# Rescheduling the last expert weight split and the layer-1 FFN remainders around the final row scatter and the start of the expert tiles

A Trainium2 kernel in raw Bass, reviewed for correctness before it was run.

## The reference

~~~python
import numpy as np
import jax
import jax.numpy as jnp
def _softmax(x, axis=-1):
    return jax.nn.softmax(x, axis=axis)
def _gelu(x):
    return jax.nn.gelu(x, approximate=True)
def _silu(x):
    return jax.nn.silu(x)
def _sigmoid(x):
    return jax.nn.sigmoid(x)
def _layernorm(x, axis=-1, eps=1e-05):
    m = jnp.mean(x, axis=axis, keepdims=True)
    v = jnp.var(x, axis=axis, keepdims=True)
    return (x - m) / jnp.sqrt(v + eps)
def _scatter_add(tgt, idx, src, axis=0):
    return tgt.at[idx].add(src)
def _segment_sum(src, seg, n):
    return jax.ops.segment_sum(src, seg, n)
kernel_name = 'mk_adaln_d2_jaxref_r8_f9ac0c'
def setup_inputs(seed: int=0):
    np.random.seed(seed)
    _w = jnp.asarray
    def _L0_attn_setup():
        import jax, jax.numpy as jnp
        import numpy as np
        D_MODEL = 128
        D_K = 128
        LN_EPS = 1e-05
        key = jax.random.key(seed)
        k1, k2, k3 = jax.random.split(key, 3)
        B, N = (4, 1024)
        J = jax.random.normal(k1, (B, N, D_MODEL), dtype=jnp.float32)
        s = 1.0 / np.sqrt(D_MODEL)
        W_Q = jax.random.uniform(k2, (D_K, D_MODEL), jnp.float32, -s, s)
        W_K = jax.random.uniform(k3, (D_K, D_MODEL), jnp.float32, -s, s)
        gamma = jnp.ones((D_MODEL,), jnp.float32)
        beta = jnp.zeros((D_MODEL,), jnp.float32)
        return {'J': J, 'W_Q': W_Q, 'W_K': W_K, 'gamma': gamma, 'beta': beta}
    _L0_attn_in = _L0_attn_setup()
    def _L0_ffn_setup():
        import jax, jax.numpy as jnp
        import numpy as np
        NUM_EXPERTS = 8
        TOP_K = 2
        D = 128
        H = 4 * D
        B, S = (4, 256)
        key = jax.random.key(seed)
        ks = jax.random.split(key, 8)
        s = 0.02
        return {'x': jax.random.normal(ks[0], (B, S, D), dtype=jnp.float32), 'gate_w': jax.random.normal(ks[1], (NUM_EXPERTS, D), dtype=jnp.float32) * s, 'gate_b': jnp.zeros((NUM_EXPERTS,), dtype=jnp.float32), 'w1': jax.random.normal(ks[2], (NUM_EXPERTS, D, H), dtype=jnp.float32) * s, 'b1': jnp.zeros((NUM_EXPERTS, H), dtype=jnp.float32), 'w2': jax.random.normal(ks[3], (NUM_EXPERTS, H, D), dtype=jnp.float32) * s, 'b2': jnp.zeros((NUM_EXPERTS, D), dtype=jnp.float32)}
    _L0_ffn_in = _L0_ffn_setup()
    _L0_c = _w((lambda *s: np.random.randn(*s).astype(np.float32) * 0.05)(4, 128))
    _L0_wmod = _w((lambda *s: np.random.randn(*s).astype(np.float32) * 0.05)(128, 6 * 128) * 128 ** (-0.5))
    def _L1_attn_setup():
        import jax, jax.numpy as jnp
        import numpy as np
        HEADS = 16
        DIM_HEAD = 64
        ANCHORS = 64
        DIM = 128
        INNER = HEADS * DIM_HEAD
        SCALE = DIM_HEAD ** (-0.5)
        key = jax.random.key(seed)
        ks = jax.random.split(key, 5)
        b, n = (8, 512)
        x = jax.random.normal(ks[0], (b, n, DIM), dtype=jnp.float32)
        W_emb = jax.random.normal(ks[1], (2 * INNER, DIM), dtype=jnp.float32) * DIM ** (-0.5)
        W_anchor = jax.random.normal(ks[2], (ANCHORS, DIM_HEAD), dtype=jnp.float32) * DIM_HEAD ** (-0.5)
        W_out = jax.random.normal(ks[3], (DIM, INNER), dtype=jnp.float32) * INNER ** (-0.5)
        b_out = jnp.zeros((DIM,), dtype=jnp.float32)
        return {'x': x, 'W_emb': W_emb, 'W_anchor': W_anchor, 'W_out': W_out, 'b_out': b_out}
    _L1_attn_in = _L1_attn_setup()
    def _L1_ffn_setup():
        import jax, jax.numpy as jnp
        import numpy as np
        D_IN, D_HID = (128, 512)
        def _ternary(key, shape):
            return jax.random.randint(key, shape, -1, 2).astype(jnp.float32)
        def _tlin(x, w, s):
            return jnp.einsum('bsi,oi->bso', x, w) * s
        key = jax.random.key(seed)
        ks = jax.random.split(key, 12)
        inv = lambda fan: 1.0 / np.sqrt(fan).astype(np.float32)
        return {'x': jax.random.normal(ks[0], (4, 256, D_IN), dtype=jnp.float32), 'w1_w': _ternary(ks[1], (D_HID, D_IN)), 'w1_s': jax.random.uniform(ks[2], (D_HID,), dtype=jnp.float32) * inv(D_IN), 'w2_w': _ternary(ks[3], (D_HID, D_IN)), 'w2_s': jax.random.uniform(ks[4], (D_HID,), dtype=jnp.float32) * inv(D_IN), 'h1_w': _ternary(ks[5], (D_HID, D_HID)), 'h1_s': jax.random.uniform(ks[6], (D_HID,), dtype=jnp.float32) * inv(D_HID), 'h2_w': _ternary(ks[7], (D_HID, D_HID)), 'h2_s': jax.random.uniform(ks[8], (D_HID,), dtype=jnp.float32) * inv(D_HID), 'w3_w': _ternary(ks[9], (D_IN, D_HID)), 'w3_s': jax.random.uniform(ks[10], (D_IN,), dtype=jnp.float32) * inv(D_HID)}
    _L1_ffn_in = _L1_ffn_setup()
    _L1_c = _w((lambda *s: np.random.randn(*s).astype(np.float32) * 0.05)(4, 128))
    _L1_wmod = _w((lambda *s: np.random.randn(*s).astype(np.float32) * 0.05)(128, 6 * 128) * 128 ** (-0.5))
    _d = {'L0_attn_J': _L0_attn_in['J'], 'L0_attn_W_Q': _L0_attn_in['W_Q'], 'L0_attn_W_K': _L0_attn_in['W_K'], 'L0_attn_gamma': _L0_attn_in['gamma'], 'L0_attn_beta': _L0_attn_in['beta'], 'L0_ffn_gate_w': _L0_ffn_in['gate_w'], 'L0_ffn_gate_b': _L0_ffn_in['gate_b'], 'L0_ffn_w1': _L0_ffn_in['w1'], 'L0_ffn_b1': _L0_ffn_in['b1'], 'L0_ffn_w2': _L0_ffn_in['w2'], 'L0_ffn_b2': _L0_ffn_in['b2'], 'L0_c': _L0_c, 'L0_wmod': _L0_wmod, 'L1_attn_W_emb': _L1_attn_in['W_emb'], 'L1_attn_W_anchor': _L1_attn_in['W_anchor'], 'L1_attn_W_out': _L1_attn_in['W_out'], 'L1_attn_b_out': _L1_attn_in['b_out'], 'L1_ffn_w1_w': _L1_ffn_in['w1_w'], 'L1_ffn_w1_s': _L1_ffn_in['w1_s'], 'L1_ffn_w2_w': _L1_ffn_in['w2_w'], 'L1_ffn_w2_s': _L1_ffn_in['w2_s'], 'L1_ffn_h1_w': _L1_ffn_in['h1_w'], 'L1_ffn_h1_s': _L1_ffn_in['h1_s'], 'L1_ffn_h2_w': _L1_ffn_in['h2_w'], 'L1_ffn_h2_s': _L1_ffn_in['h2_s'], 'L1_ffn_w3_w': _L1_ffn_in['w3_w'], 'L1_ffn_w3_s': _L1_ffn_in['w3_s'], 'L1_c': _L1_c, 'L1_wmod': _L1_wmod}
    _x0 = _d['L0_attn_J']
    _d['L0_attn_J'] = jax.random.normal(jax.random.fold_in(jax.random.key(seed), 1), (4, 1024, 128), dtype=_x0.dtype)
    del _x0
    return _d
def reference(L0_attn_J, L0_attn_W_Q, L0_attn_W_K, L0_attn_gamma, L0_attn_beta, L0_ffn_gate_w, L0_ffn_gate_b, L0_ffn_w1, L0_ffn_b1, L0_ffn_w2, L0_ffn_b2, L0_c, L0_wmod, L1_attn_W_emb, L1_attn_W_anchor, L1_attn_W_out, L1_attn_b_out, L1_ffn_w1_w, L1_ffn_w1_s, L1_ffn_w2_w, L1_ffn_w2_s, L1_ffn_h1_w, L1_ffn_h1_s, L1_ffn_h2_w, L1_ffn_h2_s, L1_ffn_w3_w, L1_ffn_w3_s, L1_c, L1_wmod):
    def _L0_attn_ref(J, W_Q, W_K, gamma, beta):
        import jax, jax.numpy as jnp
        import numpy as np
        D_MODEL = 128
        D_K = 128
        LN_EPS = 1e-05
        Q = jnp.einsum('bnd,kd->bnk', J, W_Q)
        K = jnp.einsum('bnd,kd->bnk', J, W_K)
        M = jnp.einsum('bnk,bnd->bkd', K, J)
        J_new = jnp.einsum('bnk,bkd->bnd', Q, M) / jnp.sqrt(jnp.float32(D_K)) + J
        mu = jnp.mean(J_new, axis=-1, keepdims=True)
        var = jnp.mean(jnp.square(J_new - mu), axis=-1, keepdims=True)
        return (J_new - mu) * jax.lax.rsqrt(var + LN_EPS) * gamma + beta
    def _L0_ffn_ref(x, gate_w, gate_b, w1, b1, w2, b2):
        import jax, jax.numpy as jnp
        import numpy as np
        NUM_EXPERTS = 8
        TOP_K = 2
        D = 128
        H = 4 * D
        B, S = (4, 256)
        orig_shape = x.shape
        xf = x.reshape(-1, orig_shape[-1])
        gates = xf @ gate_w.T + gate_b
        weights, indices = jax.lax.top_k(gates, TOP_K)
        weights = jax.nn.softmax(weights, axis=-1)
        out = jnp.zeros_like(xf)
        for e in range(NUM_EXPERTS):
            w_e = jnp.sum(weights * (indices == e), axis=-1, keepdims=True)
            h = jax.nn.gelu(xf @ w1[e] + b1[e], approximate=False)
            out = out + w_e * (h @ w2[e] + b2[e])
        return out.reshape(orig_shape)
    def _L1_attn_ref(x, W_emb, W_anchor, W_out, b_out):
        import jax, jax.numpy as jnp
        import numpy as np
        HEADS = 16
        DIM_HEAD = 64
        ANCHORS = 64
        DIM = 128
        INNER = HEADS * DIM_HEAD
        SCALE = DIM_HEAD ** (-0.5)
        b, n, _ = x.shape
        emb = x @ W_emb.T
        qk, v = jnp.split(emb, 2, axis=-1)
        qk = qk.reshape(b, n, HEADS, DIM_HEAD).transpose(0, 2, 1, 3)
        v = v.reshape(b, n, HEADS, DIM_HEAD).transpose(0, 2, 1, 3)
        anchor_B = qk @ W_anchor.T * SCALE
        attn = jax.nn.softmax(anchor_B, axis=-1)
        s = jnp.sum(attn, axis=-2)
        recip = s ** (-1.0)
        recip = jnp.where(jnp.isinf(recip), 0.0, recip)
        out = jnp.einsum('bhna,bhnd->bhad', attn, v)
        out = recip[..., None] * out
        out = jnp.einsum('bhna,bhad->bhnd', attn, out)
        out = out.transpose(0, 2, 1, 3).reshape(b, n, INNER)
        return out @ W_out.T + b_out
    def _L1_ffn_ref(x, w1_w, w1_s, w2_w, w2_s, h1_w, h1_s, h2_w, h2_s, w3_w, w3_s):
        import jax, jax.numpy as jnp
        import numpy as np
        D_IN, D_HID = (128, 512)
        def _ternary(key, shape):
            return jax.random.randint(key, shape, -1, 2).astype(jnp.float32)
        def _tlin(x, w, s):
            return jnp.einsum('bsi,oi->bso', x, w) * s
        h = jax.nn.silu(_tlin(x, w1_w, w1_s)) * _tlin(x, w2_w, w2_s)
        h = jax.nn.gelu(_tlin(h, h1_w, h1_s), approximate=False)
        h = jax.nn.gelu(_tlin(h, h2_w, h2_s), approximate=False)
        return _tlin(h, w3_w, w3_s)
    x = L0_attn_J
    mod = (_silu(L0_c) @ L0_wmod).reshape(L0_c.shape[0], 6, 1, -1)
    sa, ca, ga, sb, cb, gb = (mod[:, 0], mod[:, 1], mod[:, 2], mod[:, 3], mod[:, 4], mod[:, 5])
    ga = (2 * (ga >= 0) - 1) * jnp.maximum(jnp.abs(ga), 0.25)
    gb = (2 * (gb >= 0) - 1) * jnp.maximum(jnp.abs(gb), 0.25)
    h = _layernorm(x, axis=-1) * (1 + ca) + sa
    x = x + ga * _L0_attn_ref(h, L0_attn_W_Q, L0_attn_W_K, L0_attn_gamma, L0_attn_beta)
    h = _layernorm(x, axis=-1) * (1 + cb) + sb
    x = x + gb * _L0_ffn_ref(h, L0_ffn_gate_w, L0_ffn_gate_b, L0_ffn_w1, L0_ffn_b1, L0_ffn_w2, L0_ffn_b2)
    mod = (_silu(L1_c) @ L1_wmod).reshape(L1_c.shape[0], 6, 1, -1)
    sa, ca, ga, sb, cb, gb = (mod[:, 0], mod[:, 1], mod[:, 2], mod[:, 3], mod[:, 4], mod[:, 5])
    ga = (2 * (ga >= 0) - 1) * jnp.maximum(jnp.abs(ga), 0.25)
    gb = (2 * (gb >= 0) - 1) * jnp.maximum(jnp.abs(gb), 0.25)
    h = _layernorm(x, axis=-1) * (1 + ca) + sa
    x = x + ga * _L1_attn_ref(h, L1_attn_W_emb, L1_attn_W_anchor, L1_attn_W_out, L1_attn_b_out)
    h = _layernorm(x, axis=-1) * (1 + cb) + sb
    x = x + gb * _L1_ffn_ref(h, L1_ffn_w1_w, L1_ffn_w1_s, L1_ffn_w2_w, L1_ffn_w2_s, L1_ffn_h1_w, L1_ffn_h1_s, L1_ffn_h2_w, L1_ffn_h2_s, L1_ffn_w3_w, L1_ffn_w3_s)
    return x
_drawn_inputs = setup_inputs
def setup_inputs(seed=0):
    import zlib
    import numpy as np
    out = dict(_drawn_inputs(seed))
    spreads = {'L0_attn_gamma': (1.0, 0.2),
     'L0_attn_beta': (0.0, 0.1),
     'L0_ffn_gate_b': (0.0, 0.1),
     'L0_ffn_b1': (0.0, 0.1),
     'L0_ffn_b2': (0.0, 0.1),
     'L1_attn_b_out': (0.0, 0.1)}
    factors = {}
    for name, (base, spread) in spreads.items():
        noise = np.random.default_rng([zlib.crc32(name.encode()), seed]).standard_normal(out[name].shape)
        drawn = base * np.exp(spread * noise) if base else spread * noise
        out[name] = jnp.asarray(drawn.astype(out[name].dtype))
    for name, factor in factors.items():
        out[name] = (out[name] * factor).astype(out[name].dtype)
    return out
~~~

## The kernel before

This version passed the check below.

Parts that the change does not touch are left out, as marked.

~~~python
import itertools
from contextlib import ExitStack
import concourse.bass as bass
from concourse import mybir
ALU = mybir.AluOpType
ACT = mybir.ActivationFunctionType
F32 = mybir.dt.float32
F32R = mybir.dt.float32r
I32 = mybir.dt.int32
U32 = mybir.dt.uint32
X = mybir.AxisListType.X
B, N, D = 4, 1024, 128
T = N // 128
G, GT = 2, 4
GW = GT * 128
E, HC = 8, 4
H, DH, A = 16, 64, 64
AC = H * A // 128
EPS = 1e-5
ACT_HI = (0, 2)
TOP_K = 2
REGION = B * N + GW
HW = GW // 2
WIDE, HALVES = B * N * TOP_K // GW, E - 1
NT = WIDE + HALVES
TILE_ORDER = [16, 0, 1, 17, 2, 3, 4, 18, 5, 6, 7, 19, 8, 9, 10, 20, 11, 12, 13, 21, 14, 15, 22]
DUMMY = E * REGION
LATE_LOADS = 10
REST_FROM = 4
NCOL = 9
C1A0, SA0, C1B0, SB0, GA1, GABO, C1B1, SB1, GBS3 = range(NCOL)
NROW = 5
R_GG, R_GBETA, R_GB0, R_C1A1, R_SA1 = range(NROW)
TINY = 2.938737e-39
TAKEN = -3.0e38
ROOT_BITS = 1597463007.0
PREP_STEPS, MAIN_STEPS = 12, 84
# ... lines 38 to 82 left out
def build(nc, ins, out):
    ctx = ExitStack()
    with ctx:
        def sb(name, shape, dt=F32):
            return ctx.enter_context(nc.sbuf_tensor(name, shape, dt))
        def sem(name):
            return ctx.enter_context(nc.semaphore(name))
# ... lines 90 to 116 left out
        unit = sb("unit", [128, NT])
        wgt = sb("wgt", [128, B, TOP_K, T])
        pos = sb("pos", [128, B, TOP_K, T], I32)
        xbase = sb("xbase", [128, NT], I32)
        ypos = sb("ypos", [128, B, TOP_K, T], I32)
        expert = sb("expert", [128, NT], I32)
        padrow = sb("padrow", [128, E], I32)
# ... lines 124 to 134 left out
        LNS = ("L0a", "L0i", "L0b", "L1a", "L1b")
# ... lines 136 to 145 left out
        best = sb("best", [128, 4, T])
        chosen = sb("chosen", [128, B, TOP_K, T, E])
        place = sb("place", [128, TOP_K, T, E])
        rank = sb("rank", [128, T, E])
        posf = sb("posf", [128, B, TOP_K, T])
        sel = sb("sel", [128, T, E], F32R)
        tot = sb("tot", [128, E], F32R)
# ... lines 153 to 171 left out
        parts = [at(f"parts{i}", 24 * i + 8, [128, 2, 2, 2, 512], F32R) for i in range(2)]
        ffn_raw = at("ffn_raw", 0, [128, 5632])
        w_emb = at("w_emb", 48, [128, H * 128])
        w_oa = at("w_oa", 94, [128, H, 128])
# ... lines 176 to 200 left out
        yT = at("yT", 90, [128, 2, GW])
        moved = at("moved", 64, [128, B * TOP_K * T, E])
        movedf = at("movedf", 66, [128, B * TOP_K * T])
        mseg = at("mseg", 67, [128, 8, 2 * E])
        mten = at("mten", 68, [128, 8, NT])
# ... lines 206 to 213 left out
        xb = at("xb", 72, [128, 2, T, 128])
        yb = at("yb", 80, [128, TOP_K, T, 128])
        ps = ctx.enter_context(nc.psum_tensor("ps", [128, 8, 512], F32))
        scratch = nc.dram_tensor("rows_by_batch", (B, NROW * 128), F32, kind="Internal").ap()
        wsplit = nc.dram_tensor("w_split", (E, 128, 2048), F32, kind="Internal").ap()
        disp = nc.dram_tensor("rows_by_expert", (DUMMY + GW, 128), F32, kind="Internal").ap()
        ydisp = nc.dram_tensor("y_by_expert", ((2 * WIDE + HALVES) * HW, 128), F32, kind="Internal").ap()
# ... lines 221 to 227 left out
        w_stored = [sem(f"w_stored{q}") for q in range(2)]
        scattered = [sem(f"scattered{b}") for b in range(2)]
        u_pool, u_silu = sem("consts_made"), sem("silu_made")
        pe_setup = Once(sem("pe_setup"), ["cols0", "raw0", "raw1", "ww", "rows", "cols", "rest"])
# ... lines 232 to 235 left out
        pool_lo = Once(sem("pool_lo"), [(0, i) for i in range(2)])
        f_hi, f_lo = Once(sem("f_hi"), range(4)), sem("f_lo")
        u_emb, u_anch, u_anch_hi, u_vout = (sem(n) for n in ("emb_made", "anch_made", "anch_hi", "vout_made"))
        pe_zT, pe_h0 = Once(sem("pe_zT"), bgs), Once(sem("pe_h0"), bgs)
# ... lines 240 to 250 left out
        POOL_ROOTS = {"L0a": 4, "L0i": 2, "L0b": 1}
# ... lines 252 to 324 left out
        REST_PARTS = [(fab, 0), (fh1, 0), (fh1, 1024), (fh2, 0), (fh2, 1024), (fy, 0)]
        HT_BANKS = (6, 7, 0, 0)
# ... lines 327 to 329 left out
        def all_gathered(s, b):
            return gathered[s], 16 * TOP_K * (len(span(s, 0)) + GT * b)
        sets = {(0, "ab"): 0, (0, "h1"): 1, (1, "ab"): 0, (0, "h2"): 2, (1, "h1"): 1, (1, "h2"): 0}
        set_free = {(0, "ab"): (pe_fin, ("O", 1)), (0, "h1"): (pe_fin, ("O", 1)),
# ... lines 334 to 336 left out
        FFN_BANKS = 6
# ... lines 338 to 347 left out
        GATES, RANKS, COUNTS = slice(0, T * E), slice(T * E, 2 * T * E), slice(2 * T * E, 2 * T * E + E)
        L1_PARTS = [(fab, 0, 1024), (fh1, 1024, 2048), (fh2, 3072, 2048), (fy, 5120, 512)]
        def hset(s):
            return hid[:, s] if s < 2 else hidc[:, 0]
# ... lines 352 to 359 left out
        def _(sp):
# ... lines 361 to 392 left out
            for q in range(4):
# ... lines 394 to 398 left out
                if q == 2:
                    sp.wait_ge(*second_use(w_stored, 2, 16))
                    load(ffn_raw[:, :], ins["ffn"], l_ffn)
            sp.wait_ge(dve_meta, 1)
            sp.nop(nofuse=True)
# ... lines 404 to 418 left out
            def store_y(j):
                sp.wait_ge(*md_y.done(j))
                n, at_ = width(j) // 128, first_row(j)
                load(ydisp[at_:at_ + n * 128, :].rearrange("(p i) d -> p i d", i=n), ysb[:, j % 2, 0:n], y_stored[j % 2])
            for q in (2, 3):
                sp.wait_ge(*second_use(w_stored, q, 16))
# ... lines 425 to 429 left out
            for b in (B - 2, B - 1):
                sp.wait_ge(*second_use(scattered, b, TOP_K * T * 16))
            tile_rows(0)
            weights(1, 0)
# ... lines 434 to 465 left out
        def _(pool):
# ... lines 467 to 487 left out
            def scatter(b, part):
                pool.wait_ge(*act_h1.done((b, 1)))
                pool.wait_ge(*dve_pos.done(b))
                for t in part:
                    for k in range(TOP_K):
                        gp.indirect_dma_start(disp, bass.IndirectOffsetOnAxis(pos[:, b, k, t:t + 1].bitcast(U32), 0),
                                              h1[:, b % 2, t, :], None).then_inc(scattered[b % 2], 16)
            done = [0]
            def settled(ins_):
# ... lines 497 to 520 left out
            for i in range(2):
                gp.tensor_tensor(parts[0][:, :, i, 1, :], raw[0][:, i], f(parts[0][:, :, i, 0, :]), ALU.subtract)\
                    .then_inc(*pool_lo.raise_((0, i)))
            rstd("L0i", 1)
# ... lines 525 to 550 left out
            pool.wait_ge(y_stored[1], 16 * (NT // 2))
            places = [(t, k) for t in ts for k in range(TOP_K)]
            gather(0, places[0:8])
            prepared(0, 0)
# ... lines 555 to 596 left out
        def _(act):
# ... lines 598 to 604 left out
            def from_psum(bank, dst, ev, job, func=ACT.Copy, n=GW, **kw):
                sc.activation(dst, ps[:, bank, 0:n], func, **kw).then_inc(*ev.raise_(job))
            def expert_hi(q):
                act.wait_ge(*second_use(l_w, q, 32))
                if q >= 2:
# ... lines 610 to 641 left out
                copy(gs[:, :], ps[:, 1, 0:128]).then_inc(*act_gs.raise_(b))
            def h1T_out(b, g):
                act.wait_ge(*pe_zbT.done((b, g)))
                if b >= 2:
                    act.wait_ge(*pe_gate.done(b - 2))
                    act.wait_ge(*pe_h1.done((b - 2, 1)))
                from_psum(half_bank(g), h1T[:, b % 2, g, :], act_h1T, (b, g), ACT.Identity, scale=col(C1B0, b), bias=col(SB0, b))
            def h1_out(b, g):
                act.wait_ge(*pe_h1.done((b, g)))
                if b == 0:
                    act.wait_ge(l_scr, 2 * 16)
                if b >= 2:
                    act.wait_ge(*second_use(scattered, b - 2, TOP_K * T * 16))
                from_psum(half_bank(g), h1[:, b % 2, g * GT:(g + 1) * GT, :].rearrange("p t d -> p (t d)"), act_h1, (b, g))
            def tanh(b):
                act.wait_ge(*dve_gap.done(b))
                if b:
                    act.wait_ge(*dve_w.done(b - 1))
                sc.activation(th[:, :], gap[:, :], ACT.Tanh, scale=0.5).then_inc(*act_th.raise_(b))
            def raw_out(l):
                act.wait_ge(*pe_setup.done(f"raw{l}"))
                for j in range(2):
                    last = copy(mod[0:B, l, 3 * j:3 * j + 3, :].rearrange("p j d -> p (j d)"), ps[0:B, 2 + 2 * l + j, 0:384])
                last.then_inc(*act_raw.raise_(l))
            act.wait_ge(l_mod, 32)
            sc.activation(silu[:, :], silu[:, :], ACT.Silu).then_inc(u_silu, 1)
            act.wait_ge(u_pool, 5)
            load_table(ACT.Tanh)
            def first_half(b):
                for g in gs2:
                    h0T_out(b, g)
                for g in gs2:
                    h0_out(b, g)
                gram_out(b)
            raw_out(0)
            z_made(0)
            raw_out(1)
            act.wait_ge(*dve_setup.done("modt0"))
            first_half(0)
            expert_hi(0)
            z_made(1)
            first_half(1)
            z_made(2)
            act.wait_ge(*dve_setup.done("modt"))
            for b in bs:
                zb_made(b)
                for g in gs2:
                    h1T_out(b, g)
                for g in gs2:
                    h1_out(b, g)
                if b == 0:
                    z_made(3)
                tanh(b)
                if b + 2 < B:
                    first_half(b + 2)
                if b < B - 1:
                    expert_hi(b + 1)
            act.wait_ge(l_ffn, 16)
            for i, (w, at_, n) in enumerate(L1_PARTS):
                copy(w[:, 0, :], ffn_raw[:, at_:at_ + n]).then_inc(*f_hi.raise_(i))
            def x_hi(j):
                act.wait_ge(*mp_x.done(j))
                if j >= 2:
                    act.wait_ge(*mp_f.done((j - 2, HC - 1)))
                n = width(j)
                from_psum(0, hT[:, j % 2, 0, 0:n], ma_hi, j, n=n)
            def gelu(j, c):
                act.wait_ge(*mp_f.done((j, c)))
                if j:
                    act.wait_ge(*md_split.done((j - 1, c)))
                n, bias = width(j), b1sel[:, TILE_ORDER[j], c:c + 1]
                if c in ACT_HI:
                    if j >= 2:
                        act.wait_ge(*mp_s.done(j - 2))
                    sc.activation(ring[:, c, 0:n], ps[:, 2 + c, 0:n], ACT.Gelu, bias=bias)
                    from_psum(2 + c, hid[:, j % 2, c, 0, 0:n], ma_gelu, (j, c), ACT.Gelu, n, bias=bias)
                else:
                    from_psum(2 + c, ring[:, c, 0:n], ma_gelu, (j, c), ACT.Gelu, n, bias=bias)
            def y_out(j):
                act.wait_ge(*mp_s.done(j))
                if j >= 2:
                    act.wait_ge(*mp_y.done(j - 2))
                n, q = width(j), TILE_ORDER[j]
                from_psum(6 + j % 2, yT[:, j % 2, 0:n], ma_y, j, ACT.Identity, n, bias=b2sel[:, q:q + 1], scale=1.0)
            load_table(ACT.Gelu)
            act.wait_ge(f_lo, 4)
            act.wait_ge(dve_meta, 1)
            x_hi(0)
            for j in range(NT + 2):
                if j >= 2:
                    y_out(j - 2)
                for c in cs:
                    if j < NT:
                        gelu(j, c)
                    if c == 2 and j + 1 < NT:
                        x_hi(j + 1)
            def gates_scaled(b, s):
                act.wait_ge(*all_gathered(s, b))
                for t in span(s, b):
                    last = sc.activation(yb[:, 0, t, :], yb[:, 0, t, :], ACT.Copy, scale=wgt[:, b, 0, t:t + 1])
                last.then_inc(*act_y0.raise_(s))
            def hT_attn(b, s):
                bank, g, tok = hT_place(s, b)
                act.wait_ge(*pe_h2T.now(s, b))
                act.wait_ge(*pe_logits.before(T - 1, b))
                from_psum(bank, hTa[:, 0, g, tok], act_hT, s, n=128 * len(span(s, b)))
            def attnT_out(t, b):
                if t == 0:
                    act.wait_ge(*pe_ffn.before((1, "y"), b))
                for h in range(2):
                    act.wait_ge(*pe_attnT.now((t, h), b))
                    copy(attnT[:, 4 * h:4 * h + 4, t * 128:(t + 1) * 128],
                         ps[:, h, :].rearrange("p (k n) -> p k n", k=4)).then_inc(*act_attnT.raise_((t, h)))
            def hidden(g, part, b, midway=None):
                dst = hset(sets[g, part])
                def rounded_product(c):
                    if c == 0:
                        act.wait_ge(*set_free[g, part][0].now(set_free[g, part][1], b))
                    act.wait_ge(*dve_prod.now((g, c), b))
                    copy(dst[:, c, 0, :], ring[:, 2 * (c % 2) + 1, :]).then_inc(*act_hi.raise_((g, c)))
                for c in cs:
                    act.wait_ge(*pe_ffn.now((g, "a" if part == "ab" else part, c), b))
                    if part == "ab":
                        if c >= 2:
                            act.wait_ge(*dve_prod.now((g, c - 2), b))
                        else:
                            act.wait_ge(*(dve_split.now((0, "h1", 2 * c), b) if g else pe_fin.now(("C", 3), b)))
                        sc.activation(ring[:, 2 * (c % 2), :], ps[:, ffn_bank(g, "a", c), :], ACT.Silu,
                                      scale=fs[:, c:c + 1]).then_inc(*act_ffn.raise_((g, part, c)))
                        if c:
                            rounded_product(c - 1)
                        if c == HC - 1:
                            rounded_product(c)
                    else:
                        act.wait_ge(*dve_split.now({(0, "h1"): (0, "ab", 2 + c // 2), (0, "h2"): (1, "ab", 2 + c // 2),
                                                    (1, "h1"): (0, "h2", c), (1, "h2"): (1, "h1", c)}[g, part], b))
                        s = HC * (2 if part == "h1" else 3) + c
                        if c in ACT_HI:
                            if c == 0 and (g, part) in set_free:
                                act.wait_ge(*set_free[g, part][0].now(set_free[g, part][1], b))
                            sc.activation(ring[:, c, :], ps[:, ffn_bank(g, part, c), :], ACT.Gelu, scale=fs[:, s:s + 1])
                            sc.activation(dst[:, c, 0, :], ps[:, ffn_bank(g, part, c), :], ACT.Gelu, scale=fs[:, s:s + 1])\
                                .then_inc(*act_ffn.raise_((g, part, c)))
                        else:
# ... lines 786 to 874 left out
        def _(dve):
# ... lines 876 to 887 left out
            def tile_stats(own, srcs, to=stats):
                for i, s in enumerate(srcs):
                    last = v.bn_stats(to[:, i, :], s)
                settle_alone(own, last)
            def aggregated(own, k, at_, n, of=stats):
                for i in range(n):
                    last = v.bn_aggr(mv[k][:, at_ + i, :], of[:, i, :])
                settle(own, last)
                return v.tensor_scalar(ve[k][:, at_:at_ + n], mv[k][:, at_:at_ + n, 1], EPS, None, ALU.add)
            def norm_stats(own, k, at_, srcs):
                tile_stats(own, srcs)
                return aggregated(own, k, at_, len(srcs))
            def split(own, dst_hi, dst_lo, src, ev, job):
                settle(own, v.tensor_copy(dst_hi, src))
                v.tensor_tensor(dst_lo, src, f(dst_hi), ALU.subtract).then_inc(*ev.raise_(job))
            def over_e(ap):
                return ap.unsqueeze(2).broadcast_to([128, T, E])
# ... lines 905 to 920 left out
            def half_normalized(k, dst, job):
                for t in range(GT):
                    last = v.tensor_scalar(dst[:, 0, t, :], xa[:, 0, t, :], mv[k][:, t, 0:1], rs[k][:, 0, t:t + 1],
                                           ALU.subtract, ALU.mult)
                last.then_inc(*dve_z.raise_(job))
            def beta(b):
# ... lines 927 to 982 left out
            def choose(b):
# ... lines 984 to 988 left out
                for k, src in enumerate((gt, g2)):
# ... lines 990 to 993 left out
                    if k == 0:
                        settle(own, v.scalar_tensor_tensor(g2[:, :, :], chosen[:, b, 0], TAKEN, gt[:, :, :], ALU.mult, ALU.add))
                        settle(own, v.tensor_reduce(best[:, 2, :], g2[:, :, :], X, ALU.max))
                        if b:
                            dve.wait_ge(*act_th.done(b - 1))
                        v.tensor_tensor(gap[:, :], best[:, 0, :], best[:, 2, :], ALU.subtract).then_inc(*dve_gap.raise_(b))
                v.tensor_tensor(sel[:, :, :], chosen[:, b, 0], chosen[:, b, 1], ALU.add).then_inc(*dve_sel.raise_(b))
                dve.wait_ge(*dve_sel.done(b))
# ... lines 1002 to 1009 left out
            def positions(b):
# ... lines 1011 to 1015 left out
                settle(own, v.tensor_tensor(place[:, :, :, :], chosen[:, b],
                                            rank[:, :, :].unsqueeze(1).broadcast_to([128, TOP_K, T, E]), ALU.mult))
                settle(own, v.tensor_reduce(posf[:, b], place[:, :, :, :], X, ALU.add))
                v.tensor_copy(pos[:, b], posf[:, b]).then_inc(*dve_pos.raise_(b))
            SIZE, START, SHIFT, WIDE_AT, HALF_AT, PAST = 0, 1, 2, 3, 4, 5
            wide, half = slice(0, E), slice(E, 2 * E)
            def plan_tiles():
# ... lines 1023 to 1025 left out
                settle(own, v.tensor_copy(size[:, half], ps[:, 6, COUNTS]))
                v.tensor_scalar(size[:, wide], size[:, half], float(HW), None, ALU.subtract)
                settle_alone(own, v.tensor_tensor(padrow[:, :], size[:, half], erow[:, :], ALU.add))
                settle(own, v.tensor_tensor(mcmp[:, :, 0:E], size.unsqueeze(2).broadcast_to([128, 2 * E, E]),
                                            thr[:, :].unsqueeze(1).broadcast_to([128, 2 * E, E]), ALU.is_gt))
                settle(own, v.tensor_reduce(size, mcmp[:, :, 0:E], X, ALU.add))
                settle(own, v.tensor_tensor(size[:, half], size[:, half], size[:, wide], ALU.subtract))
                settle(own, v.tensor_tensor(mcmp[:, :, :], size.unsqueeze(1).broadcast_to([128, 2 * E, 2 * E]),
                                            upto[:, :, :], ALU.mult))
                ends, past = mseg[:, 6, :], mseg[:, PAST, 0:1]
                settle(own, v.tensor_reduce(ends, mcmp[:, :, :], X, ALU.add))
                settle(own, v.tensor_scalar(past, ends[:, E - 1:E], float(WIDE), float(WIDE), ALU.max, ALU.subtract))
                j_, at_, which = jv[:, 0:NT], mten[:, 0, :], mten[:, 1, :]
                settle(own, v.scalar_tensor_tensor(at_, j_, past, unit[:, :], ALU.subtract, ALU.max))
                settle(own, v.tensor_tensor(ended[:, :, :], over_j(ends, 2 * E),
                                            at_.unsqueeze(2).broadcast_to([128, NT, 2 * E]), ALU.is_le))
                settle(own, v.tensor_reduce(which, ended[:, :, :], X, ALU.add))
                settle(own, v.tensor_tensor(start, ends, size, ALU.subtract))
                v.tensor_copy(shift[:, wide], start[:, wide])
                settle(own, v.tensor_tensor(shift[:, half], start[:, half], size[:, wide], ALU.subtract))
                settle(own, v.scalar_tensor_tensor(shift.rearrange("p (a e) -> p a e", a=2),
                                                   shift.rearrange("p (a e) -> p a e", a=2), -float(GW),
# ... lines 1048 to 1053 left out
                settle(own, v.tensor_reduce(mten[:, 4, :], ended_at[:, :, :], X, ALU.add))
                settle(own, v.scalar_tensor_tensor(mten[:, 5, :], at_, float(GW), mten[:, 4, :], ALU.mult, ALU.add))
                settle(own, v.tensor_tensor(mten[:, 5, :], mten[:, 5, :], mten[:, 2, :], ALU.add))
                settle(own, v.tensor_tensor(mten[:, 3, :], which, mten[:, 3, :], ALU.subtract))
                v.tensor_scalar(mten[:, 5, :], mten[:, 5, :], float(DUMMY), None, ALU.min)
                settle(own, v.tensor_scalar(mten[:, 3, :], mten[:, 3, :], E - 1.0, None, ALU.min))
# ... lines 1060 to 1069 left out
            def y_positions():
                own = "rows"
                size, start, shift = mseg[:, SIZE, :], mseg[:, START, :], mseg[:, SHIFT, :]
                past, n = mseg[:, PAST, 0:1], B * TOP_K * T
                begin, step, from_, halves = mseg[:, WIDE_AT, wide], mseg[:, WIDE_AT, half], mseg[:, HALF_AT, wide], mseg[:, HALF_AT, half]
                settle(own, v.scalar_tensor_tensor(from_, size[:, wide], float(GW), erow[:, :], ALU.mult, ALU.add))
                settle(own, v.tensor_scalar(begin, start[:, half], past, float(WIDE), ALU.add, ALU.add))
                settle(own, v.scalar_tensor_tensor(halves, start[:, half], 2.0, begin, ALU.mult, ALU.min))
                settle(own, v.scalar_tensor_tensor(halves, halves, float(HW), from_, ALU.mult, ALU.subtract))
                settle(own, v.tensor_tensor(step, halves, shift[:, wide], ALU.add))
                posn = posf[:, :, :, :].rearrange("p b k t -> p (b k t)")
# ... lines 1081 to 1084 left out
                settle(own, v.tensor_tensor(moved[:, :, :], moved[:, :, :], over_n(step), ALU.mult))
                settle(own, v.tensor_tensor(moved[:, :, :], moved[:, :, :], over_n(shift[:, wide]), ALU.subtract))
                settle(own, v.tensor_tensor(moved[:, :, :], moved[:, :, :],
                                            chosen[:, :, :, :, :].rearrange("p b k t e -> p (b k t) e"), ALU.mult))
# ... lines 1089 to 1091 left out
            def remainders(q, i):
                dve.wait_ge(*w_hi.done(q))
                v.tensor_tensor(parts[q % 2][:, :, i, 1, :], raw[q % 2][:, i], f(parts[q % 2][:, :, i, 0, :]),
                                ALU.subtract).then_inc(*w_lo.raise_((q, i)))
            first_stats(0)
            first_sums(0)
# ... lines 1098 to 1122 left out
            dve.wait_ge(pool_rows, 1)
            v.tensor_copy(r_[:, R_GB0, :], mod[0:B, 0, 5, :]).then_inc(*dve_setup.raise_("rows1"))
            dve.wait_ge(*pe_setup.done("rows"))
            v.tensor_copy(first_rows[:, :, :].rearrange("p r d -> p (r d)"), ps[:, 6, 0:256])\
                .then_inc(*dve_setup.raise_("rows"))
            dve.wait_ge(*dve_setup.done("rows"))
            centred(0)
            norm_ready("L0a", 1)
            beta(0)
            inner_stats(0)
            first_sums(2, next_stats)
            residual_1(0)
            minus_mean("L0a", 2)
            second_stats(0)
            centred(1)
            dve.wait_ge(l_small, 8 * 16)
            dve.wait_ge(*pe_setup.done("cols"))
            pt = ps[:, 6, 0:6 * B].rearrange("p (j b) -> p b j", b=B)
            v.tensor_copy(modt[:, :, C1B0:GA1 + 1], pt[:, :, 0:3])
            v.tensor_scalar(modt[:, :, GABO], pt[:, :, 2], bout[:, :], None, ALU.mult)
            v.tensor_copy(modt[:, :, C1B1:SB1 + 1], pt[:, :, 3:5])
            v.tensor_scalar(modt[:, :, GBS3], pt[:, :, 5], fs[:, 4 * HC:4 * HC + 1], None, ALU.mult).then_inc(*dve_setup.raise_("modt"))
            settle("setup", v.tensor_copy(jv[:, :], ps[:, 6, 128:160]))
            norm_ready("L0b", 0)
            half_normalized("L0b", zb, "zb")
            v.tensor_scalar(order[:, :], jv[:, 0:E], -1.0, float(E), ALU.mult, ALU.add)
            v.tensor_scalar(erow[:, :], jv[:, 0:E], float(REGION), None, ALU.mult)
            v.tensor_scalar(tot[:, :], jv[:, 0:E], 0.0, None, ALU.mult).then_inc(*dve_setup.raise_("jv"))
            inner_stats(1)
            first_stats(3)
            first_sums(3)
            dve.wait_ge(*dve_setup.done("jv"))
            def both(q):
                for i in range(2):
                    remainders(q, i)
            choose(0)
            minus_mean("L0a", 3)
            residual_1(1, (0,))
            positions(0)
            residual_1(1, (1,))
            second_stats(1)
            norm_ready("L0b", 1)
            v.tensor_scalar(thr[:, :], jv[:, 0:E], float(GW), None, ALU.mult)
            settle("setup", v.tensor_scalar(unit[:, :], jv[:, 0:NT], 0.5, WIDE / 2.0, ALU.mult, ALU.add))
            v.tensor_tensor(unit[:, :], unit[:, :], jv[:, 0:NT], ALU.min)
            settle("setup", v.tensor_tensor(upto[:, :, :], jv[:, 0:2 * E].unsqueeze(1).broadcast_to([128, 2 * E, 2 * E]),
                                            jv[:, 0:2 * E].unsqueeze(2).broadcast_to([128, 2 * E, 2 * E]), ALU.is_le))
            for b in range(1, B):
                totals(b - 1)
                weights(b - 1)
                if b + 1 < B:
                    centred(b + 1)
                    beta(b + 1)
                    inner_stats(b + 1)
                    inverse_root("L0i", b + 1)
                for q in ((), (1,), (2, 3))[b - 1]:
                    both(q)
                choose(b)
                if b + 1 < B:
                    residual_1(b + 1)
                positions(b)
                if b + 1 < B:
                    second_stats(b + 1)
                    norm_ready("L0b", b + 1)
            totals(B - 1)
            weights(B - 1)
            plan_tiles()
            y_positions()
            v.tensor_copy(onehot[:, :], oh_f[:, :])
            v.memset(f(m32[:, :, :]), 0.0)
            for i in range(4):
                w, at_, n = L1_PARTS[i]
                dve.wait_ge(*f_hi.done(i))
                v.tensor_tensor(w[:, 1, :], ffn_raw[:, at_:at_ + n], f(w[:, 0, :]), ALU.subtract).then_inc(f_lo, 1)
            def x_lo(j):
                dve.wait_ge(*ma_hi.done(j))
                n = width(j)
                v.tensor_tensor(hT[:, j % 2, 1, 0:n], ps[:, 0, 0:n], f(hT[:, j % 2, 0, 0:n]), ALU.subtract)\
                    .then_inc(*md_lo.raise_(j))
            def split_expert(j, c):
                dve.wait_ge(*ma_gelu.done((j, c)))
                if j >= 2 and c == 0:
                    dve.wait_ge(*mp_s.done(j - 2))
                n = width(j)
                hi, lo = hid[:, j % 2, c, 0, 0:n], hid[:, j % 2, c, 1, 0:n]
                if c in ACT_HI:
                    v.tensor_tensor(lo, ring[:, c, 0:n], f(hi), ALU.subtract).then_inc(*md_split.raise_((j, c)))
                else:
                    split("experts", hi, lo, ring[:, c, 0:n], md_split, (j, c))
            def y_rows(j):
                dve.wait_ge(*mp_y.done(j))
                if j >= 2:
                    dve.wait_ge(*loaded(y_stored, j - 2))
                n = width(j)
                v.tensor_copy(ysb[:, j % 2].rearrange("p t d -> p (t d)")[:, 0:n], ps[:, 1, 0:n]).then_inc(*md_y.raise_(j))
            def rests(i):
                w, at_ = REST_PARTS[i]
                if i == 0:
                    dve.wait_ge(f_lo, 4)
                v.tensor_reduce(rest[:, i:i + 1], f(w[:, 1, at_:at_ + min(1024, w.shape[2] - at_)]), X, ALU.max,
                                apply_absolute_value=True).then_inc(u_rest, 1)
            x_lo(0)
            for j in range(NT + 2):
                for c in cs:
                    if j < NT:
                        split_expert(j, c)
                    if c == 2 and j + 1 < NT:
                        x_lo(j + 1)
                    if c == 2 and j >= 2:
                        y_rows(j - 2)
                if 0 <= j - REST_FROM < len(REST_PARTS):
                    rests(j - REST_FROM)
            def combine(b, s):
                own, t_, n = b, span_at(s, b), len(span(s, b))
                dve.wait_ge(*act_y0.now(s, b))
                for t in span(s, b):
                    last = v.scalar_tensor_tensor(yb[:, 0, t, :], yb[:, 1, t, :], wgt[:, b, 1, t:t + 1], yb[:, 0, t, :],
                                                  ALU.mult, ALU.add)
                settle(own, last)
                settle(own, v.tensor_tensor(yb[:, 0, t_, :], yb[:, 0, t_, :], over_tiles(R_GB0, b, n), ALU.mult))
                if b >= 2:
                    dve.wait_ge(out_stored[b % 2][s], 16 * (b // 2))
                v.tensor_tensor(xb[:, b % 2, t_, :], yb[:, 0, t_, :], xa[:, b, t_, :], ALU.add)\
                    .then_inc(*dve_comb.raise_(s))
                dve.wait_ge(*dve_comb.now(s, b))
                stats_of("L1a", s, b)
            def norm_tiles(k, g, b):
                return span(g, b) if k == "L1a" else range(g * GT, (g + 1) * GT)
            def stats_of(k, g, b):
                v.memset(pad[:, :], 0.0)
                ts_ = norm_tiles(k, g, b)
                norm_stats(b, k, ts_[0], [xb[:, b % 2, t, :] for t in ts_]).then_inc(*var[k].raise_(g))
            def normalized(k, g, b):
                dve.wait_ge(*root[k].now(g, b))
                for i, t in enumerate(norm_tiles(k, g, b)):
                    dst = hn[:, t, :] if k == "L1a" else misc[:, g, i * 128:(i + 1) * 128]
                    last = v.tensor_scalar(dst, xb[:, b % 2, t, :], mv[k][:, t, 0:1], rs[k][:, 0, t:t + 1],
                                           ALU.subtract, ALU.mult)
                last.then_inc(*norm[k].raise_(g))
            def residual(p, g, bank, b):
                x_ = xb[:, b % 2, g * GT:(g + 1) * GT, :]
                dve.wait_ge(*pe_res.now((p, g), b))
                v.tensor_tensor(x_, x_, ps[:, bank, :].rearrange("p (t d) -> p t d", t=GT), ALU.add)\
                    .then_inc(*dve_res.raise_((p, g)))
                if p == "A":
                    dve.wait_ge(*dve_res.now((p, g), b))
                    stats_of("L1b", g, b)
            def hT_attn(s, b):
                bank, g, tok = hT_place(s, b)
                dve.wait_ge(*act_hT.now(s, b))
                v.tensor_tensor(hTa[:, 1, g, tok], ps[:, bank, 0:128 * len(span(s, b))], f(hTa[:, 0, g, tok]), ALU.subtract)\
                    .then_inc(*dve_hTa.raise_(s))
            def hT_ffn(g, b):
                dve.wait_ge(*act_h3T.now(g, b))
                if g == 0:
                    dve.wait_ge(*pe_ffn.before((1, "b", HC - 1), b))
                split(b, hT[:, 0, g, :], hT[:, 1, g, :], misc[:, g, :], dve_hT, ("ffn", g))
            def neg_max(t, b):
# ... lines 1281 to 1304 left out
            def hidden(g, part, b, midway=None):
# ... lines 1306 to 1309 left out
                def remainder(c, slot):
                    v.tensor_tensor(dst[:, c, 1, :], ring[:, slot, :], f(dst[:, c, 0, :]), ALU.subtract)\
                        .then_inc(*dve_split.raise_((g, part, c)))
                def product_remainder(c):
# ... lines 1314 to 1344 left out
            dve.wait_ge(u_anch_hi, 1)
            v.tensor_tensor(anch[:, 1, :], a_raw[:, :], f(anch[:, 0, :]), ALU.subtract)\
                .then_inc(u_anch, 1)
            dve.wait_ge(u_emb, 3)
# ... lines 1349 to 1430 left out
        def _(pe):
# ... lines 1432 to 1520 left out
            pe.wait_ge(u_silu, 1)
            for j, at_ in enumerate((1, 0)):
                last = te.matmul(ps[:, 1, j * B:(j + 1) * B], wm[:, 0, at_ * 128:(at_ + 1) * 128], silu[:, 0:4],
                                 start=True, stop=True)
            last.then_inc(*pe_setup.raise_("cols0"))
# ... lines 1526 to 1550 left out
            pe.wait_ge(*dve_setup.done("rows"))
            for j, (l, at_) in enumerate([(0, 4), (0, 3), (1, 2), (1, 4), (1, 3), (1, 5)]):
                te.transpose(ps[:, 6, j * B:(j + 1) * B], mod[0:B, l, at_, :], ident[0:B, 0:B])
            pe.wait_ge(*dve_setup.done("consts"))
            te.matmul(ps[:, 6, 128:256], ones_r[:, :], ltri[:, :], start=True, stop=True).then_inc(*pe_setup.raise_("cols"))
# ... lines 1556 to 1701 left out
            def first_layer(g, b, all_):
                pe.wait_ge(*dve_hT.now(("ffn", g), b))
                for c in cs:
                    for k in "ab":
                        pe.wait_ge(*bank_read((g, k, c), b))
                        at_ = ("ab".index(k) * HC + c) * 128
                        three(ps[:, ffn_bank(g, k, c), :], lambda i: fab[:, i, at_:at_ + 128], lambda i: hT[:, i, g, :],
                              True, True, all_).then_inc(*pe_ffn.raise_((g, k, c)))
            def hidden_layer(g, part, w, src, b, all_, midway=None):
                x = hset(sets[g, src])
                for pair in range(2):
                    if pair and midway:
                        midway()
                    for kc in cs:
                        pe.wait_ge(*dve_split.now((g, src, kc), b))
                        for o in (2 * pair, 2 * pair + 1):
                            if kc == 0:
                                pe.wait_ge(*bank_read((g, part, o), b))
                            at_ = kc * 512 + o * 128
                            last_ = three(ps[:, ffn_bank(g, part, o), :], lambda i: w[:, i, at_:at_ + 128],
                                          lambda i: x[:, kc, i, :], kc == 0, kc == HC - 1, all_)
                            if kc == HC - 1:
# ... lines 1724 to 1829 left out
def kernel(**inputs):
# ... lines 1831 to 1862 left out
    aps = {k: nc.dram_tensor(f"in_{k}", a.shape, mybir.dt.from_np(a.dtype), kind="ExternalInput").ap()
           for k, a in arrays.items()}
    out = nc.dram_tensor("out_x", (B, N, D), F32, kind="ExternalOutput").ap()
# ... lines 1866 to 1869 left out
~~~

## The change

The change shortens the path from routing the last batch to the first expert tile. The fourth weight split moves behind batch 3's routing on ScalarE and VectorE, so that the positions, and with them the row scatter, are ready sooner. The layer-1 FFN remainders, which are long VectorE operations with two SBUF inputs, are held until the scatter on GpSimd is nearly done. They are then run around the first tile's `x_lo(0)`, and ScalarE waits for them only after `x_hi(0)`.

~~~diff
--- before.py
+++ after.py
@@ -693,10 +693,11 @@
                     z_made(3)
                 tanh(b)
                 if b + 2 < B:
                     first_half(b + 2)
-                if b < B - 1:
+                if b < 2:
                     expert_hi(b + 1)
+            expert_hi(3)
             act.wait_ge(l_ffn, 16)
             for i, (w, at_, n) in enumerate(L1_PARTS):
                 copy(w[:, 0, :], ffn_raw[:, at_:at_ + n]).then_inc(*f_hi.raise_(i))
             def x_hi(j):
@@ -723,11 +724,11 @@
                     act.wait_ge(*mp_y.done(j - 2))
                 n, q = width(j), TILE_ORDER[j]
                 from_psum(6 + j % 2, yT[:, j % 2, 0:n], ma_y, j, ACT.Identity, n, bias=b2sel[:, q:q + 1], scale=1.0)
             load_table(ACT.Gelu)
-            act.wait_ge(f_lo, 4)
             act.wait_ge(dve_meta, 1)
             x_hi(0)
+            act.wait_ge(f_lo, 4)
             for j in range(NT + 2):
                 if j >= 2:
                     y_out(j - 2)
                 for c in cs:
@@ -1174,27 +1175,24 @@
                     centred(b + 1)
                     beta(b + 1)
                     inner_stats(b + 1)
                     inverse_root("L0i", b + 1)
-                for q in ((), (1,), (2, 3))[b - 1]:
+                for q in ((), (1,), (2,))[b - 1]:
                     both(q)
                 choose(b)
                 if b + 1 < B:
                     residual_1(b + 1)
                 positions(b)
                 if b + 1 < B:
                     second_stats(b + 1)
                     norm_ready("L0b", b + 1)
+            both(3)
             totals(B - 1)
             weights(B - 1)
             plan_tiles()
             y_positions()
             v.tensor_copy(onehot[:, :], oh_f[:, :])
             v.memset(f(m32[:, :, :]), 0.0)
-            for i in range(4):
-                w, at_, n = L1_PARTS[i]
-                dve.wait_ge(*f_hi.done(i))
-                v.tensor_tensor(w[:, 1, :], ffn_raw[:, at_:at_ + n], f(w[:, 0, :]), ALU.subtract).then_inc(f_lo, 1)
             def x_lo(j):
                 dve.wait_ge(*ma_hi.done(j))
                 n = width(j)
                 v.tensor_tensor(hT[:, j % 2, 1, 0:n], ps[:, 0, 0:n], f(hT[:, j % 2, 0, 0:n]), ALU.subtract)\
@@ -1220,9 +1218,17 @@
                 if i == 0:
                     dve.wait_ge(f_lo, 4)
                 v.tensor_reduce(rest[:, i:i + 1], f(w[:, 1, at_:at_ + min(1024, w.shape[2] - at_)]), X, ALU.max,
                                 apply_absolute_value=True).then_inc(u_rest, 1)
+            def ffn_remainders(parts_):
+                for i in parts_:
+                    w, at_, n = L1_PARTS[i]
+                    dve.wait_ge(*f_hi.done(i))
+                    v.tensor_tensor(w[:, 1, :], ffn_raw[:, at_:at_ + n], f(w[:, 0, :]), ALU.subtract).then_inc(f_lo, 1)
+            dve.wait_ge(scattered[1], (2 * TOP_K * T - 3) * 16)
+            ffn_remainders((0, 1))
             x_lo(0)
+            ffn_remainders((2, 3))
             for j in range(NT + 2):
                 for c in cs:
                     if j < NT:
                         split_expert(j, c)
~~~

## The check

The check is the build for the chip, then a run in the instruction-level simulator with its race detector on. The run must end, and the outputs must be finite and agree with the reference within bounds. The ways it can end:

A. it passes
B. a data race: two accesses to the same memory (SBUF, PSUM or DRAM) that nothing orders, a PSUM bank conflict among them
C. a semaphore race: a wait that different increments can meet, or an increment or clear that is not ordered with a wait and can change what the wait sees
D. deadlock or hang: instructions wait on each other for ever, whether the build finds the cycle, the simulator stops, or the run times out
E. NaN or inf turns up in an output or on the way
F. wrong values: finite, but they differ from the reference by more than the check allows
G. a read of memory that was never written or still holds another tile's data, or an access out of bounds
H. the build refuses the kernel: no space, an operand or instruction that the hardware rules do not allow, or a check of the builder such as low-precision accumulation
I. the chip stops the program with an error

## The review, before the run

**New wait on `scattered[1]` (least trusted).** `scatter(b, part)` issues one indirect DMA per (t, k), each with `.then_inc(scattered[b % 2], 16)`. Batches 1 and 3 share `scattered[1]`. Each issues TOP_K * T = 16 DMAs, so the final value is 32 * 16 = 512.

The existing waits all ask for a full count.
- `h1_out(3)` waits for batch 1's 256 through `second_use(scattered, b - 2, TOP_K * T * 16)`. Batch 3's DMAs cannot be issued before that, because `scatter(3)` waits for `act_h1.done((b, 1))`.
- SP waits for the full count of batches 2 and 3.

The new line is `dve.wait_ge(scattered[1], (2 * TOP_K * T - 3) * 16)`, which is 29 * 16 = 464. After the settled 256 it needs 208 more, or 13 of batch 3's 16 DMAs.
- Nothing stops the Pool queue from having all 16 in flight. `scatter` has no wait between DMAs, apart from any split by `part`.
- Any 13 completions can therefore meet the wait, and so can partial increments from all 16.
- The Trainium skill's DMA page says that completions are not FIFO per issuing engine, that an intermediate value does not tell which bytes landed, and that each in-flight slot needs its own semaphore.
- No data hangs on this wait; it only delays VectorE. A checker of semaphore order judges the wait itself, though, and three increments of the same semaphore remain unordered with it.
- It is closed only if the checker treats DMAs of one Pool queue as completing in order, and no line shown establishes that.

**Deadlock.**
- `x_hi(0)` no longer waits for `f_lo`, so it can raise `ma_hi` 0. `x_lo(0)` then passes, `ffn_remainders((2, 3))` brings `f_lo` to 4, and ScalarE enters the tile loop. No shown SP, Pool or PE line waits for `f_lo`.
- `both(3)` waits for `w_hi` of 3, which `expert_hi(3)` raises after `tanh(3)`. `tanh(3)` needs `dve_gap` 3 from `choose(3)` and `dve_w` 2, both earlier on VectorE.
- `weights(3)` comes after `both(3)`, and `tanh(3)` precedes `expert_hi(3)`, so there is no cycle.
- The scatter needs `dve_pos` 3 and `act_h1`, both produced before the new wait. The value 464 is reachable.

**Counts.** `ffn_remainders` runs over (0, 1) and (2, 3), giving four increments of `f_lo` against the two waits for 4. `both` still runs for q = 1, 2, 3 in that order, and `expert_hi` for 0 to 3. `rests(0)` still waits for `f_lo` 4.

**`ffn_raw` reuse.** It spans 0 to 22 KiB of the arena. Formerly `x_hi(0)` and `x_lo(0)` followed all four remainders.
- Now `hT[:, 0]` is written while parts 2 and 3 are unread. This is safe only if `hT` lies outside those 22 KiB, and its address is not shown.
- - The writes to `ring` and `hid` still follow the ScalarE wait for `f_lo` 4.
- The load into `ffn_raw` still follows the second store of `parts[0]`.

**`raw[1]` and `parts[1]`.** `both(3)` used to precede `dve_gap` 3, and so it preceded the ScalarE copies into `fab`, `fh1`, `fh2` and `fy`. That ordering is gone.
- An overlap of those tensors with `raw[1]` would now race.
- An overlap with `parts[1]` would have raced before too, since the store of q = 3 was never ordered with the copies.
- Separate storage is the likely layout.
- SP still waits for `w_stored` of 2 and 3.

**PSUM.** `x_hi(0)` and `x_lo(0)` read bank 0 in the same order as before, through `mp_x` and `ma_hi`. No bank assignment changes.

**Numerics, shapes and uninitialised reads.** The same operations run on the same slices. `w[:, 1, :]` is complete before `rests` reads it. Nothing here affects finiteness or rounding.

Chances: A 0.28, B 0.09, C 0.56, D 0.03, E 0.01, F 0.01, G 0.01, H 0.01, I 0.00.

Forecast: C

## The result

The version failed with a semaphore race.

~~~text
SemaphoreRace: DVE (I-4026) waits for semaphore $120 scattered1 >= 464, which can be met by Pool (I-1191) (incremented it to 272), Pool (I-1194) (incremented it to 288), Pool (I-1197) (incremented it to 304), Pool (I-1200) (incremented it to 320), Pool (I-1203) (incremented it to 336), Pool (I-1206) (incremented it to 352), Pool (I-1209) (incremented it to 368), Pool (I-1212) (incremented it to 384), Pool (I-1215) (incremented it to 400), Pool (I-1218) (incremented it to 416), Pool (I-1221) (incremented it to 432), Pool (I-1224) (incremented it to 448), Pool (I-1227) (incremented it to 464) and also by Pool (I-1200) (incremented it to 320), Pool (I-1203) (incremented it to 336), Pool (I-1206) (incremented it to 352), Pool (I-1209) (incremented it to 368), Pool (I-1212) (incremented it to 384), Pool (I-1215) (incremented it to 400), Pool (I-1218) (incremented it to 416), Pool (I-1221) (incremented it to 432), Pool (I-1224) (incremented it to 448), Pool (I-1227) (incremented it to 464), Pool (I-1230) (incremented it to 480), Pool (I-1233) (incremented it to 496), Pool (I-1236) (incremented it to 512): on hardware the wait may pass after either.
~~~

## The repair

A later version passed the same check. Against the failing version:

~~~diff
--- before.py
+++ after.py
@@ -1218,19 +1218,19 @@
                 if i == 0:
                     dve.wait_ge(f_lo, 4)
                 v.tensor_reduce(rest[:, i:i + 1], f(w[:, 1, at_:at_ + min(1024, w.shape[2] - at_)]), X, ALU.max,
                                 apply_absolute_value=True).then_inc(u_rest, 1)
             def ffn_remainders(parts_):
                 for i in parts_:
                     w, at_, n = L1_PARTS[i]
                     dve.wait_ge(*f_hi.done(i))
                     v.tensor_tensor(w[:, 1, :], ffn_raw[:, at_:at_ + n], f(w[:, 0, :]), ALU.subtract).then_inc(f_lo, 1)
-            dve.wait_ge(scattered[1], (2 * TOP_K * T - 3) * 16)
+            dve.wait_ge(*second_use(scattered, B - 1, TOP_K * T * 16))
             ffn_remainders((0, 1))
             x_lo(0)
             ffn_remainders((2, 3))
             for j in range(NT + 2):
                 for c in cs:
                     if j < NT:
                         split_expert(j, c)
                     if c == 2 and j + 1 < NT:
                         x_lo(j + 1)
~~~

## Why

The fault is one line on VectorE: `dve.wait_ge(scattered[1], (2 * TOP_K * T - 3) * 16)`.

`scatter(b, part)` issues one indirect DMA for each (t, k). Each ends in `.then_inc(scattered[b % 2], 16)`. With `N = 1024`, T is 8, and `TOP_K` is 2, so a batch issues 16 DMAs and adds 256. Batches 1 and 3 share `scattered[1]`, so its final value is 512. The new wait asks for (32 - 3) * 16 = 464.

The first 256 are settled before batch 3 begins. `h1_out(3)` waits on `second_use(scattered, b - 2, TOP_K * T * 16)`, and `scatter(3)` waits for `act_h1.done((b, 1))`. Batch 3 therefore contributes the values 272 to 512 in sixteen steps, and the wait needs 208 more, which is 13 of those steps.

No wait is printed between the DMAs of one `scatter` call. The checker treats their completions as unordered, so which 13 have finished is open. The message names two such sets:
- The first runs from "incremented it to 272" to "incremented it to 464", the first 13 of batch 3.
- The second runs from "incremented it to 320" to "incremented it to 512", the last 13.

The message's list starts at 272. This agrees with the first 256 being settled and leaves batch 3's own completions as the only ambiguity.

The repair replaces that line with `dve.wait_ge(*second_use(scattered, B - 1, TOP_K * T * 16))`. The definition of `second_use` lies in lines left out. SP uses the same expression for batches 2 and 3, and a full count for batch 3 on this semaphore is 512. All 32 increments are needed to reach 512, so only one set of DMAs can meet the wait. This cures the race, because the condition itself becomes unambiguous. The price is that the remainders start after the whole scatter instead of near its end.

That line is the only difference between the failing version and the one that passed. Everything else in the change was in the passing version unaltered:
- `expert_hi(3)` after the batch loop
- `both(3)` after the loop
- the move of `act.wait_ge(f_lo, 4)` behind `x_hi(0)`
- the split of the remainders around `x_lo(0)`

None of these causes the failure. The passing run also clears the possible overlaps of `hT` with `ffn_raw` and of `raw[1]` with the layer-1 weights, as far as this check can see.

Dropping the wait altogether should also remove the message, and by the code shown the `f_hi` waits would still order the operands of `ffn_remainders` (not run). It would also give up the hold on VectorE. No timing is shown, so whether the hold is worth having, at 464 or at 512, is not settled.

## On a chip

From the code shown, no wrong data would follow on a chip. The wait only delays VectorE from `ffn_remainders` on, the operands of `ffn_remainders` are ordered by `f_hi`, and SP waits for the full scatter counts of batches 2 and 3 before `tile_rows(0)`. The ambiguity itself is real, since the Trainium skill's page "DMA: Bandwidth & Descriptors" says that an intermediate count does not tell which bytes have landed. What varies is the moment VectorE is released, and code that read scattered rows behind such a wait could see stale ones.

## The review in hindsight

The review was right. The deciding step was counting 32 * 16 = 512 on `scattered[1]`, setting it against 464, and seeing that 13 of batch 3's 16 DMAs suffice and that nothing orders them. It also separated data safety from the semaphore rule: "No data hangs on this wait" was not taken as a reason to pass it. Showing that batch 1's 256 were settled placed the ambiguity inside batch 3, where the message puts it.

One phrase is loose. "three increments of the same semaphore remain unordered with it" could suggest that three particular DMAs are the problem, although the review says just before that any 13 completions can meet the wait. None of the 16 is by itself ordered before the wait, and the late ones need not be the last three, as the message's second set shows by leaving out the first three.

## What to carry to other kernels

When several DMAs in flight add to one semaphore, wait for the total of everything issued on it so far, and check that no further DMA on it can be issued before that total has landed, since its early increments could fill the count. A threshold a few completions short can be met by different sets of DMAs, and one issuing queue does not order their completions. This holds even for a wait used only to time the work and not to guard data, because the checker judges the wait itself. For each new wait, divide the threshold by the increment and ask whether exactly one set of increments can reach it.
